# A change to a kernel

A Trainium2 kernel in raw Bass. Each change is traced through the code before it is run; then its result is given, and at the end why.

## The inputs

From the reference program:

~~~python
kernel_name = 'mk_vit_tower_postln_d1_tok_img768_r4_76e0e3'
~~~

The reference program's inputs, by name, type and shape:

~~~text
x: float32 [64, 3, 112, 112]
L0_tok_W: float32 [192, 768]
L0_attn_w_attn: float32 [192, 576]
L0_attn_b_attn: float32 [576]
L0_attn_w_proj: float32 [192, 192]
L0_attn_b_proj: float32 [192]
L0_attn_rel_emb: float32 [511, 16]
L0_ffn_Wg: float32 [8, 192]
L0_ffn_bg: float32 [8]
L0_ffn_Wqkv: float32 [576, 192]
L0_ffn_bqkv: float32 [576]
L0_ffn_Wproj: float32 [192, 192]
L0_ffn_bproj: float32 [192]
L0_ffn_A: float32 [8, 16, 192]
L0_ffn_ba: float32 [8, 16]
L0_ffn_Bm: float32 [8, 576, 16]
L0_ffn_bb: float32 [8, 576]
~~~

## The kernel

This version passes the check below. Parts that the changes do not touch are left out, as marked.

~~~python
from contextlib import ExitStack
import concourse.bass as bass
from concourse import mybir
F32 = mybir.dt.float32
BF16 = mybir.dt.bfloat16
U32 = mybir.dt.uint32
ALU = mybir.AluOpType
ACT = mybir.ActivationFunctionType
AX = mybir.AxisListType
S = 49
T = 2 * S
TILES = 32
TOK = TILES * T
NB = 128
BLOCKS = (TOK + NB - 1) // NB
E = 192
C = 96
H = 12
KX = 6
NE = 8
R = 16
ER = NE * R
PB = 64
PP = PB + S
HB = 3
HB2 = 8
AW = NB + S - 1
RING = 6 * T
LEAD = 8
XS = 5
OS = 3
VR = 6
VB = 4
SCALE = 0.25
LORA_SCALE = 2.0
EPS = 1e-5
NEG = -1e30
V0 = 384
def first_token(b):
    return NB * b
def tokens(b):
    return min(NB, TOK - NB * b)
def last_tile(b):
    return (NB * b + tokens(b) - 1) // T
def first_use(b):
    return max(0, -(-(NB * b - T + 1) // T))
def block_of(t):
    return (T * t + T - 1) // NB
CHAINS = [(1, t) for t in range(LEAD)]
# ... lines 50 to 53 left out
SLOT2 = [CHAINS.index((2, t)) for t in range(TILES)]
TAIL = SLOT1[-1] + 1
def attention_of(n):
    return CHAINS[n][0] if n < TAIL else 0
def by_slot(slots):
    return lambda n: [b for b in range(BLOCKS) if slots[b] == n]
START = [SLOT1[first_use(b)] for b in range(BLOCKS)]
DONE1 = [SLOT1[last_tile(b)] + (b == BLOCKS - 1) for b in range(BLOCKS)]
DONE2 = [SLOT2[last_tile(b)] + (b == BLOCKS - 1) for b in range(BLOCKS)]
FIRST = -3
SLOTS = max(DONE2) + 3
ROUTED = [n + 4 + (n > LEAD and attention_of(n + 5) == 2) for n in DONE1]
WORK = {n: 0.0 for n in range(-9, SLOTS)}
# ... lines 67 to 72 left out
EMBED = [max(FIRST, n - 3) for n in START]
QKV1 = [max(FIRST + 1, n - 2) for n in START]
QKV2 = [max(ROUTED[b] + 1, SLOT2[first_use(b)] - 2) for b in range(BLOCKS)]
for slots, work in ((EMBED, 13), (QKV1, 14 - 3), (QKV2, 19)):
    for n in slots:
        WORK[n] += work
def spread(slots, work, window):
    for n in slots:
        WORK[n] -= work
    best = {FIRST - 1: (0, [])}
    for b in range(BLOCKS):
        first, last = window(b)
        reached = {}
        for n in range(first, last + 1):
            cost = (WORK[n] + work) ** 2 - WORK[n] ** 2
            ways = [(c + cost + 2000 * (m == n), way + [n]) for m, (c, way) in best.items() if m <= n]
            if ways:
                reached[n] = min(ways)
        best = reached
    slots[:] = min(best.values())[1]
    for n in slots:
        WORK[n] += work
for _ in range(8):
    spread(EMBED, 13, lambda b: (max(FIRST, START[b] - 8), max(FIRST, QKV1[b] - 1)))
    spread(QKV1, 14 - 3, lambda b: (max(FIRST + 1, START[b] - 5, EMBED[b] + 1), max(FIRST + 1, START[b] - 2)))
    spread(QKV2, 19, lambda b: (ROUTED[b] + 1, max(ROUTED[b] + 1, SLOT2[first_use(b)] - 2 + (SLOT2[first_use(b)] > len(CHAINS) - 6))))
embeds = by_slot(EMBED)
turns = by_slot(QKV1)
out1 = by_slot([n + 2 for n in DONE1])
turns1 = by_slot([n + 3 for n in DONE1])
routers = by_slot(ROUTED)
qkv2s = by_slot(QKV2)
OUT2 = [n + 2 + (n + 2 in [m + 2 for m in DONE1]) for n in DONE2]
out2 = by_slot(OUT2)
norm2 = by_slot([n + (n < len(CHAINS)) for n in OUT2])
def h1_bank(n):
    return 6 if turns(n) and not qkv2s(n) else 4
def embed_bank(n):
    return 6 if turns(n) or qkv2s(n) else 5
def moves(t):
    found = []
    for s in range(2):
        at = 0
        while at < S:
            b, row = divmod(T * t + S * s + at, NB)
            k = min(NB - row, S - at)
            found.append((b, row, s, at, k))
            at += k
    return found
def moved(t):
    return 32 * sum(len(moves(u)) for u in range(t % VB, t + 1, VB))
def tiles_from(n, slots):
    return [t for t in range(TILES) if slots[block_of(t)] == n]
def attention(n):
    return CHAINS[n] if 0 <= n < len(CHAINS) else (0, 0)
def pieces(b):
    slot, n = first_token(b) % RING, tokens(b)
    head = min(n, RING - slot)
    return [(slot, 0, head)] + ([(0, head, n - head)] if n > head else [])
def build(nc, x, tok_w, w1a_in, w1b_in, add1_in, const_in, p1_in, lora_in, w2_in, b2_in, p2_in, out):
    with ExitStack() as ctx:
        def sb(name, shape, dt=F32):
            return ctx.enter_context(nc.sbuf_tensor(name, shape, dt))
        def sem(name):
            return ctx.enter_context(nc.semaphore(name))
        ps = ctx.enter_context(nc.psum_tensor("ps", [128, 8, 512], F32))
        const = sb("const", [128, 266])
        ident = const[:, 0:128]
# ... lines 141 to 146 left out
        xs = sb("xs", [128, XS, KX, NB])
# ... lines 148 to 165 left out
        class Layer:
            def __init__(self, n):
# ... lines 168 to 183 left out
                self.qk_done = sem(f"qk_done{n}")
                self.qk_ready = sem(f"qk_ready{n}")
                self.kbd_ready = sem(f"kbd_ready{n}")
                self.v_done = sem(f"v_done{n}")
                self.v_rows = sem(f"v_rows{n}")
                self.v_ready = [sem(f"v_ready{n}_{u}") for u in range(VB)]
                self.proj_done = sem(f"proj_done{n}")
                self.res_ready = sem(f"res_ready{n}")
                self.st_ready = sem(f"st_ready{n}")
                self.mv_ready = sem(f"mv_ready{n}")
                self.lnv_ready = sem(f"lnv_ready{n}")
                self.rstd_ready = sem(f"rstd_ready{n}")
                self.shift_ready = sem(f"shift_ready{n}")
                self.ln_ready = sem(f"ln_ready{n}")
        L1 = Layer(1)
        L2 = Layer(2)
        probs = [sb(f"probs{u}", [PP, H, 64]) for u in range(2)]
        pt = [sb(f"pt{u}", [PP, 6, PP]) for u in range(2)]
        mx = sb("mx", [PP, H])
        psum = sb("psum", [PP, H])
        rsum = sb("rsum", [PP, H])
        o_sb = [sb(f"o{u}", [128, E]) for u in range(OS)]
        nmax = sb("nmax", [128, BLOCKS])
        ex = sb("ex", [128, NE])
        esum = sb("esum", [128, 1])
        resum = sb("resum", [128, 1])
        top8 = sb("top8", [128, 8])
        idx8 = sb("idx8", [128, 8], U32)
# ... lines 212 to 216 left out
        scores_done = sem("scores_done")
        mx_ready = sem("mx_ready")
        sub_ready = sem("sub_ready")
        exp_ready = sem("exp_ready")
        sum_ready = sem("sum_ready")
# ... lines 222 to 237 left out
        hw_ready = sem("hw_ready")
# ... lines 239 to 242 left out
        x_loaded = [sem(f"x_loaded{u}") for u in range(XS)]
# ... lines 244 to 259 left out
        zeros_ready = sem("zeros_ready")
        block = ctx.enter_context(nc.Block())
        @block.sync
        def _(sp):
            for u in range(3):
                sp.dma_start(xs[:, 0, 2 * u:2 * u + 2], x[0, :, 2 * u:2 * u + 2]).then_inc(x0_loaded[u], 16)
            sp.dma_start(xs[:, 1], x[1]).then_inc(x_loaded[1], 16)
            sp.dma_start(w1a[:], w1a_in).then_inc(w1a_loaded, 16)
            sp.dma_start(w1b[:], w1b_in).then_inc(w1b_loaded, 16)
            sp.dma_start(add1[:], add1_in).then_inc(add1_loaded, 16)
            sp.dma_start(p1[:], p1_in).then_inc(p1_loaded, 16)
            def load_late(n):
                if n == 1:
                    sp.dma_start(lora[:], lora_in).then_inc(lora_loaded, 16)
                if n == 2:
                    sp.dma_start(w2[:], w2_in).then_inc(w2_loaded, 16)
                if n == 3:
                    sp.dma_start(b2[:], b2_in).then_inc(b2_loaded, 16)
                if n == 6:
                    sp.dma_start(p2[:], p2_in).then_inc(p2_loaded, 16)
            def place_values(L, t, slot_of):
                sp.wait_ge(v1_ready if L is L1 else L.v_rows, block_of(t) + 1)
                if t >= VB:
                    sp.wait_ge(pv_done, slot_of[t - VB] + 1)
                for b, row, s, at, k in moves(t):
                    for e in range(2):
                        sp.dma_start(L.vbd[t % VB][e * PB + at:e * PB + at + k, s].rearrange("p (u e c) -> p u e c", u=3, e=2)[:, :, e],
                                     L.vrow[b % VR][row:row + k, e * C:(e + 1) * C].rearrange("p (u c) -> p u c", u=3)).then_inc(L.v_ready[t % VB], 16)
            sp.wait_ge(zeros_ready, 2)
            for n in range(FIRST, SLOTS):
                for t in tiles_from(n - 1, QKV1):
# ... lines 291 to 294 left out
                for b in norm2(n):
                    k = tokens(b)
                    sp.wait_ge(L2.ln_ready, b + 1)
                    sp.dma_start(out[first_token(b):first_token(b) + k], o_sb[b % OS][0:k]
                                 ).then_inc(out_stored[b % OS], 16)
            for u in range(OS):
                sp.wait_ge(out_stored[u], 16 * len(range(u, BLOCKS, OS)))
        @block.gpsimd
        def _(pool):
# ... lines 304 to 315 left out
            moved_k = masks_ready, 1
            def block_diagonal(n):
                nonlocal moved_k
                layer, t = attention(n)
                if not layer:
                    return
                L, slot_of = (L1, SLOT1) if layer == 1 else (L2, SLOT2)
                pool.wait_ge(L.qk_ready, block_of(t) + 1)
                if t >= 2:
                    pool.wait_ge(scores_done, slot_of[t - 2] + 1)
                if L is L1:
                    pool.wait_ge(*upper)
                at = T * t % RING
                for e in range(2):
                    last = nc.gpsimd.tensor_scalar(L.kbd[t % 2][:, e], L.k[:, :, at:at + T], L.mask[:, e:e + 1], L.scale,
                                                   ALU.mult, ALU.mult)
                last.then_inc(L.kbd_ready, 1)
                if L is L1:
                    moved_k = L1.kbd_ready, t + 1
            def normalise(L, b, to):
                nonlocal upper
                k = tokens(b)
                pool.wait_ge(*moved_k)
                pool.wait_ge(L.rstd_ready, b + 1)
                nc.gpsimd.tensor_scalar(L.shift[0:k, b:b + 1], L.mv[0:k, b, 0:1], L.rstd[0:k, b:b + 1], -1.0,
                                        ALU.mult, ALU.mult).then_inc(L.shift_ready, 1)
                pool.wait_ge(L.shift_ready, b + 1)
                nc.gpsimd.tensor_scalar(to, L.res[b % 2][0:k], L.rstd[0:k, b:b + 1], L.shift[0:k, b:b + 1],
                                        ALU.mult, ALU.add).then_inc(L.ln_ready, 1)
                upper = L.ln_ready, b + 1
            def bias_values(b):
                nonlocal upper
                k = tokens(b)
                if b == 0:
                    pool.wait_ge(add1_loaded, 16)
                pool.wait_ge(*moved_k)
                pool.wait_ge(L1.v_rows, b + 1)
                nc.gpsimd.tensor_tensor(L1.vrow[b % VR][0:k], L1.vrow[b % VR][0:k], v_add[0:k], ALU.add
                                        ).then_inc(v1_ready, 1)
                upper = v1_ready, b + 1
            for n in (-2, -1):
                block_diagonal(n + 2)
                for b in turns(n):
                    bias_values(b)
            for n in range(SLOTS):
                for b in out1(n):
                    normalise(L1, b, h[0:tokens(b), b, :])
                for b in norm2(n):
                    if b >= OS:
                        pool.wait_ge(out_stored[b % OS], 16 * (b // OS))
                    normalise(L2, b, o_sb[b % OS][0:tokens(b)])
                block_diagonal(n + 2)
                for b in turns(n):
                    bias_values(b)
        @block.tensor
        def _(pe):
            def embed(b, bank, free, pieces=range(KX)):
                k = tokens(b)
                if free:
                    pe.wait_ge(*free)
                if b > 0:
                    pe.wait_ge(x_loaded[b % XS], 16 * ((b - 1) // XS + 1 if b % XS == 0 else b // XS + 1))
                for m in pieces:
                    if b == 0 and m % 2 == 0:
                        pe.wait_ge(x0_loaded[m // 2], 16)
                        pe.wait_ge(tokw_loaded[m // 2], 16)
                    last = nc.tensor.matmul(ps[0:k, bank, 0:E], xs[:, b % XS, m, 0:k], tokw[:, m, :],
                                            start=(m == 0), stop=(m == KX - 1))
                if m == KX - 1:
                    last.then_inc(emb_done, 1)
                return h_ready, b + 1
            def transpose_h(b, free):
                k = tokens(b)
                if free:
                    pe.wait_ge(*free)
                pe.wait_ge(h_ready, b + 1)
                if b == 0:
                    pe.wait_ge(const_loaded, 16)
                nc.tensor.transpose(ps[:, 5, 0:k], h[0:k, b, 0:128], ident[0:k, 0:k])
                nc.tensor.transpose(ps[0:64, 5, NB:NB + k], h[0:k, b, 128:E], ident[0:k, 0:k]).then_inc(htr_done, 1)
                return rest_ready, b + 1
            def project_qkv1(b, free, emptied):
# ... lines 398 to 401 left out
                def chunk(m):
                    return ps[:, 4:6, :].rearrange("p b n -> p (b n)")[:, 256 + m * NB:256 + m * NB + k]
# ... lines 404 to 416 left out
                return L1.qk_ready, b + 1
            def project_qk2(b, free):
                k, lo = tokens(b), first_token(b)
                if free:
                    pe.wait_ge(*free)
                for m in range(3):
                    cols = slice(m * 128, (m + 1) * 128)
                    nc.tensor.matmul(ps[:, 4, m * NB:m * NB + k], w2[0:C, 1, cols], h1t[0:C, 1, b % HB2, 0:k],
                                     start=True, stop=False)
                    nc.tensor.matmul(ps[:, 4, m * NB:m * NB + k], w2[:, 0, cols], h1t[:, 0, b % HB2, 0:k],
                                     start=False, stop=False)
                    last = nc.tensor.matmul(ps[:, 4, m * NB:m * NB + k], b2[:, cols], hwt[:, b % HB2, 0:k],
                                            start=False, stop=True)
                last.then_inc(L2.qk_done, 1)
                return L2.qk_ready, b + 1
            def scores(L, t, n):
                if n > 0:
                    pe.wait_ge(sub_ready, n)
                else:
                    pe.wait_ge(masks_ready, 1)
                if L is L1:
                    for half in range(2):
                        rows = slice(64 * half, 64 * half + 64)
                        nc.tensor.matmul(ps[:, half, 0:6 * S], ident2_bf[rows], causal[rows], start=True, stop=False)
                pe.wait_ge(L.kbd_ready, t + 1)
                at = T * t % RING
                for m in range(3):
                    for half in range(2):
                        for s in range(2):
                            last = nc.tensor.matmul(
                                ps[s * PB:s * PB + S, half, m * T:(m + 1) * T],
                                L.q[32 * half:32 * half + 32, m, at + s * S:at + (s + 1) * S],
                                L.kbd[t % 2][32 * half:32 * half + 32, :, m, s * S:(s + 1) * S],
                                start=(L is L2), stop=(L is L2 or m == 2))
                last.then_inc(scores_done, 1)
            def project_v(L, b, parts, free):
                k = tokens(b)
                if free:
                    pe.wait_ge(*free)
                for m, (src, w) in enumerate(parts):
                    last = nc.tensor.matmul(ps[0:k, 5, 0:E], src[:, 0:k], w[:, V0:V0 + E],
                                            start=(m == 0), stop=(m == len(parts) - 1))
                last.then_inc(L.v_done, 1)
                return L.v_rows, b + 1
            def transpose_probs(n, free):
                pf = probs[n % 2][:].rearrange("p h j -> p (h j)")
                if n > 0:
                    pe.wait_ge(yt_ready, n)
                if free:
                    pe.wait_ge(*free)
                pe.wait_ge(p_ready, n + 1)
                for half in range(2):
                    for g in range(3):
                        k = (3 * half + g) * 128
                        last = nc.tensor.transpose(ps[0:PP, 2 + half, g * PP:(g + 1) * PP], pf[:, k:k + PP],
                                                   ident[0:PP, 0:PP])
                    last.then_inc(ptr_done[half], 1)
            def weigh_values(L, t, n):
                pe.wait_ge(L.v_ready[t % VB], moved(t))
                values = L.vbd[t % VB][:].rearrange("p s (u c g) -> p s u c g", u=3, g=2)
                for half in range(2):
                    pe.wait_ge(pt_ready[half], n + 1)
                    for s in range(2):
                        for g in range(3):
                            last = nc.tensor.matmul(
                                ps[32 * g:32 * g + 32, 2, half * T + s * S:half * T + (s + 1) * S],
                                values[:, s, (3 * half + g) // 2, :, (3 * half + g) % 2],
                                pt[n % 2][:, 3 * half + g, s * PB:s * PB + S], start=True, stop=True)
                last.then_inc(pv_done, 1)
            def out_project(L, w, b, slot_of, free):
                k, lo = tokens(b), first_token(b)
                if free:
                    pe.wait_ge(*free)
                pe.wait_ge(yt_ready, slot_of[last_tile(b)] + 1)
                nc.tensor.matmul(ps[0:k, 6, 0:E], yt[0:C, 1, lo:lo + k], w[0:C, 1, :], start=True, stop=False)
                nc.tensor.matmul(ps[0:k, 6, 0:E], yt[:, 0, lo:lo + k], w[:, 0, :], start=False, stop=True
                                 ).then_inc(L.proj_done, 1)
                return L.res_ready, b + 1
            def transpose_h1(b, bank, free):
                k = tokens(b)
                if free:
                    pe.wait_ge(*free)
                pe.wait_ge(L1.ln_ready, b + 1)
                for c in range(2):
                    last = nc.tensor.transpose(ps[0:C, bank, c * NB:c * NB + k], h[0:k, b, c * C:(c + 1) * C],
                                               ident[0:k, 0:k])
                last.then_inc(h1tr_done, 1)
                return h1t_ready, b + 1
            def route(b):
                k, lo = tokens(b), first_token(b)
                if b > 0:
                    pe.wait_ge(hw_ready, b)
                pe.wait_ge(h1t_ready, b + 1)
                nc.tensor.matmul(ps[0:k, 7, 0:ER + NE], h1t[0:C, 1, b % HB2, 0:k], lora[0:C, 1, :],
                                 start=True, stop=False)
                nc.tensor.matmul(ps[0:k, 7, 0:ER + NE], h1t[0:C + 1, 0, b % HB2, 0:k], lora[:, 0, :],
                                 start=False, stop=True).then_inc(route_done, 1)
            def transpose_hw(b):
                k = tokens(b)
                pe.wait_ge(hw_ready, b + 1)
                nc.tensor.transpose(ps[0:1 + NE, 3, 128:128 + k], comb[0:k], ident[0:k, 0:k])
                nc.tensor.transpose(ps[0:ER, 3, 0:k], hw[0:k], ident[0:k, 0:k]).then_inc(hwtr_done, 1)
                return hwt_ready, b + 1
            def values2(b):
                return [(h1t[0:C, 1, b % HB2], w2[0:C, 1, :]), (h1t[:, 0, b % HB2], w2[:, 0, :]),
                        (hwt[:, b % HB2], b2[:])]
            def keep_busy(count):
                pe.wait_ge(L2.qk_ready, BLOCKS)
                for _ in range(count):
                    nc.tensor.matmul(ps[:, 4, 0:128], ident, ident, start=True, stop=True)
            LAST = len(CHAINS) - 1
            bank3 = bank4 = bank5 = bank6 = None
            for n in range(FIRST, SLOTS):
                before, u = attention(n - 1)
                for b in out1(n):
                    if b == 0:
                        pe.wait_ge(p1_loaded, 16)
                        pe.wait_ge(ones_ready, 1)
                    bank6 = out_project(L1, p1, b, SLOT1, bank6)
                bare = bool(routers(n) and not turns(n) and not qkv2s(n) and not embeds(n))
                if not bare:
                    for b in out2(n):
                        if b == 0:
                            pe.wait_ge(p2_loaded, 16)
                        if n > LAST:
                            keep_busy(2)
                        bank6 = out_project(L2, p2, b, SLOT2, bank6)
                split = bool(n <= 0 and turns(n))
                if split:
                    for b in embeds(n):
                        embed(b, 6, bank6, range(KX // 2))
                for b in turns(n):
                    bank5 = transpose_h(b, bank5)
                if split:
                    for b in embeds(n):
                        bank6 = embed(b, 6, None, range(KX // 2, KX))
                if before:
                    if n == 1:
                        pe.wait_ge(zeros_ready, 2)
                    if n == LAST:
                        keep_busy(5)
                    if n == LAST + 1:
                        keep_busy(4)
                    transpose_probs(n - 1, bank3)
                    if n >= LAST:
                        keep_busy(3)
                for b in turns1(n):
                    if h1_bank(n) == 6:
                        bank6 = transpose_h1(b, 6, bank6)
                    else:
                        bank4 = transpose_h1(b, 4, bank4)
                for b in qkv2s(n):
                    pe.wait_ge(hwt_ready, b + 1)
                    if b == 0:
                        pe.wait_ge(w2_loaded, 16)
                        pe.wait_ge(b2_loaded, 16)
                    bank5 = project_v(L2, b, values2(b), bank5)
                    bank4 = project_qk2(b, bank4)
                for b in turns(n):
                    pe.wait_ge(ht_ready, b + 1)
                    if b == 0:
                        pe.wait_ge(w1a_loaded, 16)
                        pe.wait_ge(w1b_loaded, 16)
                    bank4 = bank5 = project_qkv1(b, bank4, bank5)
                if not split:
                    for b in embeds(n):
                        if embed_bank(n) == 5:
                            bank5 = embed(b, 5, bank5)
                        else:
                            bank6 = embed(b, 6, bank6)
                if before == 1:
                    weigh_values(L1, u, n - 1)
                if before == 2:
                    weigh_values(L2, u, n - 1)
                if bare:
                    for b in out2(n):
                        if b == 0:
                            pe.wait_ge(p2_loaded, 16)
                        if n > LAST:
                            keep_busy(2)
                        bank6 = out_project(L2, p2, b, SLOT2, bank6)
                layer, t = attention(n + 1)
                fresh = bool(layer == 2 and block_of(t) in qkv2s(n))
                if layer and not fresh:
                    scores(L1 if layer == 1 else L2, t, n + 1)
                for b in routers(n):
                    bank3 = transpose_hw(b)
                for b in turns1(n):
                    if b == 0:
                        pe.wait_ge(lora_loaded, 16)
                    route(b)
                if fresh:
                    scores(L2, t, n + 1)
        @block.scalar
        def _(act):
            nc.scalar.preload_act_table_set("natural_log_exp_and_others")
            for u in range(3):
                act.dma_start(tokw[:, 2 * u:2 * u + 2], tok_w[:, 2 * u:2 * u + 2]).then_inc(tokw_loaded[u], 16)
            act.dma_start(const[:], const_in).then_inc(const_loaded, 16)
            def load_x(b):
                act.dma_start(xs[:, b % XS], x[b]).then_inc(x_loaded[b % XS], 16)
            for b in range(2, XS):
                load_x(b)
            def take_h(b, bank):
                k = tokens(b)
                act.wait_ge(emb_done, b + 1)
                nc.scalar.copy(h[0:k, b, :], ps[0:k, bank, 0:E]).then_inc(h_ready, 1)
                if b + XS < BLOCKS:
                    load_x(b + XS)
            def take_ht(b):
                k = tokens(b)
                act.wait_ge(htr_done, b + 1)
                if b >= HB:
                    act.wait_ge(L1.v_done, b - HB + 1)
                nc.scalar.copy(ht0[:, b % HB, 0, 0:k], ps[:, 5, 0:k]).then_inc(ht_ready, 1)
                for p0 in (0, 64):
                    last = nc.scalar.copy(ht0[p0:p0 + 64, b % HB, 1, 0:k], ps[0:64, 5, NB:NB + k])
                last.then_inc(rest_ready, 1)
            def take_k2(b):
                L = L2
                act.wait_ge(L.qk_done, b + 1)
                gone = last_tile(b) - RING // T
                if gone >= 0:
                    act.wait_ge(scores_done, SLOT2[gone] + 1)
                src = ps[:, 4, 0:3 * NB].rearrange("p (m n) -> p m n", m=3)
                for slot, at, k in pieces(b):
                    nc.scalar.copy(L.k[:, :, slot:slot + k], src[64:128, :, at:at + k])
            def take_q2(b):
                L = L2
                src = ps[:, 4, 0:3 * NB].rearrange("p (m n) -> p m n", m=3)
                for slot, at, k in pieces(b):
                    last = nc.scalar.activation(L.q[:, :, slot:slot + k], src[0:64, :, at:at + k], ACT.Copy,
                                                scale=SCALE)
                last.then_inc(L.qk_ready, 1)
            def exponent(n):
                act.wait_ge(sub_ready, n + 1)
                p = probs[n % 2][:, :, 0:S]
                nc.scalar.activation(p, p, ACT.Exp).then_inc(exp_ready, 1)
            def take_v(L, b, at, slot_of):
                k = tokens(b)
                act.wait_ge(L.v_done, b + 1)
                if b >= VR:
                    act.wait_ge(pv_done, slot_of[last_tile(b - VR)] + 1)
                nc.scalar.copy(L.vrow[b % VR][0:k], ps[0:k, 5, at:at + E]).then_inc(L.v_rows, 1)
            def take_pt(n):
                if n >= 2:
                    act.wait_ge(pv_done, n - 1)
                for half in range(2):
                    act.wait_ge(ptr_done[half], n + 1)
                    nc.scalar.copy(pt[n % 2][:, 3 * half:3 * half + 3, :].rearrange("p g i -> p (g i)"),
                                   ps[0:PP, 2 + half, 0:3 * PP]).then_inc(pt_ready[half], 1)
            def take_y(n, t):
                act.wait_ge(pv_done, n + 1)
                nc.scalar.copy(yt[0:C, :, T * t:T * t + T],
                               ps[0:C, 2, 0:2 * T].rearrange("p (c t) -> p c t", c=2)).then_inc(yt_ready, 1)
            def take_h1(b, bank):
                k, lo = tokens(b), first_token(b)
                act.wait_ge(h1tr_done, b + 1)
                if b >= HB2:
                    act.wait_ge(L2.qk_done, b - HB2 + 1)
                nc.scalar.copy(h1t[0:C, :, b % HB2, 0:k],
                               ps[0:C, bank, 0:2 * NB].rearrange("p (c t) -> p c t", c=2)[:, :, 0:k]
                               ).then_inc(h1t_ready, 1)
            def router_exp(b):
                k = tokens(b)
                act.wait_ge(nmax_ready, b + 1)
                nc.scalar.activation(ex[0:k], ps[0:k, 7, ER:ER + NE], ACT.Exp, bias=nmax[0:k, b:b + 1],
                                     accum_out=esum[0:k, 0:1]).then_inc(ex_ready, 1)
            def take_hw(b):
                k, lo = tokens(b), first_token(b)
                act.wait_ge(hwtr_done, b + 1)
                nc.scalar.copy(h1t[C:C + 1 + NE, 0, b % HB2, 0:k], ps[0:1 + NE, 3, 128:128 + k])
                nc.scalar.copy(hwt[:, b % HB2, 0:k], ps[0:ER, 3, 0:k]).then_inc(hwt_ready, 1)
            def inverse_deviation(L, b):
                k = tokens(b)
                act.wait_ge(L.mv_ready, b + 1)
                nc.scalar.activation(L.lnv[0:k, b:b + 1], L.mv[0:k, b, 1:2], ACT.Ln, bias=eps_col[0:k, 0:1]
                                     ).then_inc(L.lnv_ready, 1)
                act.wait_ge(L.lnv_ready, b + 1)
                nc.scalar.activation(L.rstd[0:k, b:b + 1], L.lnv[0:k, b:b + 1], ACT.Exp, scale=-0.5
                                     ).then_inc(L.rstd_ready, 1)
            for n in range(FIRST, SLOTS):
                layer, t = attention(n)
                before, u = attention(n - 1)
                for b in routers(n):
                    router_exp(b)
                for b in turns(n):
                    take_ht(b)
                if n <= 0 and turns(n):
                    for b in embeds(n):
                        take_h(b, 6)
                if before:
                    take_pt(n - 1)
                for b in turns1(n):
                    take_h1(b, h1_bank(n))
                if n == 0:
                    act.wait_ge(masks_ready, 1)
                if layer:
                    exponent(n)
                for b in norm2(n):
                    inverse_deviation(L2, b)
                for b in qkv2s(n):
                    take_v(L2, b, 0, SLOT2)
                    take_k2(b)
                    if turns(n) or embeds(n):
                        take_q2(b)
                for b in turns(n):
                    take_v(L1, b, NB, SLOT1)
                if not (n <= 0 and turns(n)):
                    for b in embeds(n):
                        take_h(b, embed_bank(n))
                if before:
                    take_y(n - 1, u)
                if not turns(n) and not embeds(n):
                    for b in qkv2s(n):
                        take_q2(b)
                for b in out1(n):
                    inverse_deviation(L1, b)
                for b in routers(n):
                    take_hw(b)
        @block.vector
        def _(dve):
            nc.vector.memset(probs[0][:], 0.0)
            for u in range(VB):
                last = nc.vector.memset(L1.vbd[u][:], 0.0)
            last.then_inc(zeros_ready, 1)
            nc.vector.memset(probs[1][:], 0.0)
            nc.vector.memset(comb[:], 1.0)
            for u in range(VB):
                last = nc.vector.memset(L2.vbd[u][:], 0.0)
            last.then_inc(zeros_ready, 1)
            nc.vector.memset(yt[C:C + 1, 0, :], 1.0)
            nc.vector.memset(h1t[C:C + 1 + NE, 0], 1.0).then_inc(ones_ready, 1)
            dve.wait_ge(zeros_ready, 2)
            dve.wait_ge(const_loaded, 16)
            dve.wait_ge(add1_loaded, 16)
            nc.vector.tensor_tensor(qk_add, qk_add, qk_bias[:, :, None].to_broadcast([128, 3, AW]), ALU.add
                                    ).then_inc(add1_ready, 1)
            dve.wait_ge(add1_ready, 1)
            score_view = ps[0:PP, 0:2, 0:6 * S].rearrange("p b (h j) -> p b h j", j=S)
            def probs_view(n):
                return probs[n % 2][:].rearrange("p (b h) j -> p b h j", b=2)[:, :, :, 0:S]
            def spread(a):
                return a[:].rearrange("p (b h) -> p b h", b=2)[:, :, :, None].to_broadcast([PP, 2, 6, S])
            def largest(n):
                dve.wait_ge(scores_done, n + 1)
                nc.vector.tensor_reduce(mx[:].rearrange("p (b h) -> p b h", b=2), score_view, AX.X, ALU.max
                                        ).then_inc(mx_ready, 1)
            def subtract(n):
                dve.wait_ge(mx_ready, n + 1)
                if n >= 2:
                    dve.wait_ge(ptr_done[1], n - 1)
                nc.vector.tensor_tensor(probs_view(n), score_view, spread(mx), ALU.subtract
                                        ).then_inc(sub_ready, 1)
            def take_qk1(b):
                dve.wait_ge(L1.qk_done, b + 1)
                dve.wait_ge(L1.v_rows, b + 1)
                gone = last_tile(b) - RING // T
                if gone >= 0:
                    dve.wait_ge(scores_done, SLOT1[gone] + 1)
                src = ps[:, 4:6, :].rearrange("p b n -> p (b n)")[:, 256:256 + 3 * NB].rearrange("p (m n) -> p m n", m=3)
                place = first_token(b) % S
                for slot, at, k in pieces(b):
                    last = nc.vector.tensor_tensor(qk1[:, :, slot:slot + k], src[:, :, at:at + k],
                                                   qk_add[:, :, place + at:place + at + k], ALU.add)
                last.then_inc(L1.qk_ready, 1)
            def sum_probs(n):
                dve.wait_ge(exp_ready, n + 1)
                nc.vector.tensor_reduce(psum[:].rearrange("p (b h) -> p b h", b=2), probs_view(n), AX.X, ALU.add
                                        ).then_inc(sum_ready, 1)
            def invert_sums(n):
                dve.wait_ge(sum_ready, n + 1)
                nc.vector.reciprocal(rsum[:], psum[:]).then_inc(rsum_ready, 1)
            def scale_probs(n):
                dve.wait_ge(rsum_ready, n + 1)
                nc.vector.tensor_tensor(probs_view(n), probs_view(n), spread(rsum), ALU.mult).then_inc(p_ready, 1)
            def add_residual(L, b):
                k = tokens(b)
                dve.wait_ge(L.proj_done, b + 1)
                if b >= 2:
                    dve.wait_ge(L.ln_ready, b - 1)
                nc.vector.tensor_tensor(L.res[b % 2][0:k], ps[0:k, 6, 0:E], h[0:k, b, :], ALU.add
                                        ).then_inc(L.res_ready, 1)
            def ln_stats(L, b):
                k = tokens(b)
                dve.wait_ge(L.res_ready, b + 1)
                nc.vector.bn_stats(L.st[0:k], L.res[b % 2][0:k]).then_inc(L.st_ready, 1)
            def ln_aggregate(L, b):
                k = tokens(b)
                dve.wait_ge(L.st_ready, b + 1)
                nc.vector.memset(L.pad[:], 0.0)
                nc.vector.bn_aggr(L.mv[0:k, b, :], L.st[0:k]).then_inc(L.mv_ready, 1)
            def router_max(b):
                k = tokens(b)
                dve.wait_ge(route_done, b + 1)
                nc.vector.tensor_reduce(nmax[0:k, b:b + 1], ps[0:k, 7, ER:ER + NE], AX.X, ALU.max,
                                        negate=True).then_inc(nmax_ready, 1)
            def combine(b):
                k = tokens(b)
# ... lines 816 to 818 left out
                nc.vector.reciprocal(resum[0:k], esum[0:k])
                nc.vector.max(top8[0:k], ex[0:k]).then_inc(router_step, 1)
                dve.wait_ge(router_step, 4 * b + 1)
                nc.vector.tensor_scalar(en[0:k], ex[0:k], resum[0:k, 0:1], LORA_SCALE, ALU.mult, ALU.mult)
                nc.vector.max_index(idx8[0:k], top8[0:k], ex[0:k]).then_inc(router_step, 1)
                dve.wait_ge(router_step, 4 * b + 2)
                nc.vector.scalar_tensor_tensor(out=pick0[0:k], in0=iota8[0:k], scalar=idx8[0:k, 0:1], in1=en[0:k],
                                               op0=ALU.is_equal, op1=ALU.mult)
                nc.vector.scalar_tensor_tensor(out=pick1[0:k], in0=iota8[0:k], scalar=idx8[0:k, 1:2], in1=en[0:k],
                                               op0=ALU.is_equal, op1=ALU.mult).then_inc(router_step, 1)
                dve.wait_ge(router_step, 4 * b + 3)
                nc.vector.tensor_tensor(comb[0:k, 1:1 + NE], pick0[0:k], pick1[0:k], ALU.add).then_inc(router_step, 1)
                dve.wait_ge(router_step, 4 * b + 4)
                nc.vector.tensor_tensor(
                    hw[0:k].rearrange("p (e r) -> p e r", e=NE),
                    ps[0:k, 7, 0:ER].rearrange("p (e r) -> p e r", e=NE),
                    comb[0:k, 1:1 + NE][:, :, None].to_broadcast([k, NE, R]), ALU.mult).then_inc(hw_ready, 1)
            for n in range(FIRST, SLOTS):
                layer, t = attention(n)
                for b in routers(n):
                    router_max(b)
                if layer:
                    largest(n)
                    subtract(n)
                for b in out1(n):
                    add_residual(L1, b)
                for b in out2(n):
                    add_residual(L2, b)
                for b in out1(n):
                    ln_stats(L1, b)
                for b in routers(n):
                    combine(b)
                for b in out1(n):
                    ln_aggregate(L1, b)
                if layer:
                    sum_probs(n)
                    invert_sums(n)
                    scale_probs(n)
                for b in out2(n):
                    ln_stats(L2, b)
                for b in out2(n):
                    ln_aggregate(L2, b)
                for b in turns(n):
                    take_qk1(b)
_INS = ['x', 'L0_tok_W', 'L0_attn_w_attn', 'L0_attn_b_attn', 'L0_attn_w_proj', 'L0_attn_b_proj', 'L0_attn_rel_emb',
        'L0_ffn_Wg', 'L0_ffn_bg', 'L0_ffn_Wqkv', 'L0_ffn_bqkv', 'L0_ffn_Wproj', 'L0_ffn_bproj', 'L0_ffn_A',
        'L0_ffn_ba', 'L0_ffn_Bm', 'L0_ffn_bb']
_OUT = ((64, 49, 192), 'float32')
def kernel(**inputs):
# ... lines 868 to 872 left out
    def zeros(*shape):
        return _np.zeros(shape, _np.float32)
# ... lines 875 to 893 left out
    for m in range(3):
        add1[64:128, m * AW:(m + 1) * AW] = _np.tile(places, (4, 1))
# ... lines 896 to 898 left out
    const[:, 128:256] = _np.tile(_np.eye(64, dtype=_np.float32), (2, 2))
# ... lines 900 to 920 left out
    for name, laid in (('x', px), ('tokw', tokw), ('w1a', w1a), ('w1b', w1b), ('add1', add1), ('const', const),
# ... lines 922 to 924 left out
        args.append(nc.dram_tensor(f"in_{name}", laid.shape, _mybir.dt.from_np(laid.dtype),
                                   kind="ExternalInput").ap())
    args.append(nc.dram_tensor("out_0", (TOK, E), _mybir.dt.from_np(_np.dtype(_OUT[1])), kind="ExternalOutput").ap())
# ... lines 928 to 931 left out
~~~

## The check

Each version is built for the chip and then run in the instruction-level simulator with its race detector on. The run must end, and the outputs must be finite and agree with the reference within bounds. A version can fail by a data race, a semaphore race, a deadlock, NaN or inf, wrong values, a read of memory that it has not written, or a refusal by the build. The simulator fills memory that was never written with NaN and refuses most reads of bytes that still belong to an earlier tile.

## Change 1, to the kernel above

~~~diff
--- before.py
+++ after.py
@@ -95,20 +95,25 @@
 for _ in range(8):
     spread(EMBED, 13, lambda b: (max(FIRST, START[b] - 8), max(FIRST, QKV1[b] - 1)))
     spread(QKV1, 14 - 3, lambda b: (max(FIRST + 1, START[b] - 5, EMBED[b] + 1), max(FIRST + 1, START[b] - 2)))
-    spread(QKV2, 19, lambda b: (ROUTED[b] + 1, max(ROUTED[b] + 1, SLOT2[first_use(b)] - 2 + (SLOT2[first_use(b)] > len(CHAINS) - 6))))
+    spread(QKV2, 19, lambda b: (ROUTED[b] + 1, max(ROUTED[b] + 1, SLOT2[first_use(b)] - 2 + (len(CHAINS) - 6 < SLOT2[first_use(b)] < len(CHAINS) - 1))))
 embeds = by_slot(EMBED)
 turns = by_slot(QKV1)
 out1 = by_slot([n + 2 for n in DONE1])
 turns1 = by_slot([n + 3 for n in DONE1])
 routers = by_slot(ROUTED)
 qkv2s = by_slot(QKV2)
-OUT2 = [n + 2 + (n + 2 in [m + 2 for m in DONE1]) for n in DONE2]
+OUT2 = [n + 2 + (n + 2 in [m + 2 for m in DONE1] + [len(CHAINS) - 2]) for n in DONE2]
 out2 = by_slot(OUT2)
 norm2 = by_slot([n + (n < len(CHAINS)) for n in OUT2])
 def h1_bank(n):
     return 6 if turns(n) and not qkv2s(n) else 4
 def embed_bank(n):
     return 6 if turns(n) or qkv2s(n) else 5
+def urgent(b):
+    return SLOT2[first_use(b)] - QKV2[b] <= 1 or b == BLOCKS - 1
+LAST = len(CHAINS) - 1
+def score_bank(n):
+    return 4 if n == LAST else 0
 def moves(t):
     found = []
     for s in range(2):
@@ -199,7 +204,7 @@
         L2 = Layer(2)
         probs = [sb(f"probs{u}", [PP, H, 64]) for u in range(2)]
         pt = [sb(f"pt{u}", [PP, 6, PP]) for u in range(2)]
-        mx = sb("mx", [PP, H])
+        mx = [sb(f"mx{u}", [PP, H]) for u in range(2)]
         psum = sb("psum", [PP, H])
         rsum = sb("rsum", [PP, H])
         o_sb = [sb(f"o{u}", [128, E]) for u in range(OS)]
@@ -266,6 +271,7 @@
             sp.dma_start(xs[:, 1], x[1]).then_inc(x_loaded[1], 16)
             sp.dma_start(w1a[:], w1a_in).then_inc(w1a_loaded, 16)
             sp.dma_start(w1b[:], w1b_in).then_inc(w1b_loaded, 16)
+            sp.dma_start(xs[:, 2], x[2]).then_inc(x_loaded[2], 16)
             sp.dma_start(add1[:], add1_in).then_inc(add1_loaded, 16)
             sp.dma_start(p1[:], p1_in).then_inc(p1_loaded, 16)
             def load_late(n):
@@ -358,13 +364,18 @@
                 for b in turns(n):
                     bias_values(b)
             for n in range(SLOTS):
+                layer, t = attention(n + 2)
+                known = bool(layer and (QKV1 if layer == 1 else QKV2)[block_of(t)] < n)
+                if known:
+                    block_diagonal(n + 2)
                 for b in out1(n):
                     normalise(L1, b, h[0:tokens(b), b, :])
                 for b in norm2(n):
                     if b >= OS:
                         pool.wait_ge(out_stored[b % OS], 16 * (b // OS))
                     normalise(L2, b, o_sb[b % OS][0:tokens(b)])
-                block_diagonal(n + 2)
+                if not known:
+                    block_diagonal(n + 2)
                 for b in turns(n):
                     bias_values(b)
         @block.tensor
@@ -431,7 +442,11 @@
                 return L2.qk_ready, b + 1
             def scores(L, t, n):
                 if n > 0:
-                    pe.wait_ge(sub_ready, n)
+                    if n == LAST:
+                        pe.wait_ge(L2.qk_ready, BLOCKS)
+                        pe.wait_ge(L2.v_rows, BLOCKS)
+                    else:
+                        pe.wait_ge(sub_ready, n)
                 else:
                     pe.wait_ge(masks_ready, 1)
                 if L is L1:
@@ -444,7 +459,7 @@
                     for half in range(2):
                         for s in range(2):
                             last = nc.tensor.matmul(
-                                ps[s * PB:s * PB + S, half, m * T:(m + 1) * T],
+                                ps[s * PB:s * PB + S, score_bank(n) + half, m * T:(m + 1) * T],
                                 L.q[32 * half:32 * half + 32, m, at + s * S:at + (s + 1) * S],
                                 L.kbd[t % 2][32 * half:32 * half + 32, :, m, s * S:(s + 1) * S],
                                 start=(L is L2), stop=(L is L2 or m == 2))
@@ -521,10 +536,9 @@
                 return [(h1t[0:C, 1, b % HB2], w2[0:C, 1, :]), (h1t[:, 0, b % HB2], w2[:, 0, :]),
                         (hwt[:, b % HB2], b2[:])]
             def keep_busy(count):
-                pe.wait_ge(L2.qk_ready, BLOCKS)
+                pe.wait_ge(hw_ready, BLOCKS)
                 for _ in range(count):
-                    nc.tensor.matmul(ps[:, 4, 0:128], ident, ident, start=True, stop=True)
-            LAST = len(CHAINS) - 1
+                    nc.tensor.matmul(ps[:, 7, 0:128], ident, ident, start=True, stop=True)
             bank3 = bank4 = bank5 = bank6 = None
             for n in range(FIRST, SLOTS):
                 before, u = attention(n - 1)
@@ -541,7 +555,7 @@
                         if n > LAST:
                             keep_busy(2)
                         bank6 = out_project(L2, p2, b, SLOT2, bank6)
-                split = bool(n <= 0 and turns(n))
+                split = bool(n <= 1 and turns(n))
                 if split:
                     for b in embeds(n):
                         embed(b, 6, bank6, range(KX // 2))
@@ -560,6 +574,8 @@
                     transpose_probs(n - 1, bank3)
                     if n >= LAST:
                         keep_busy(3)
+                    if n == LAST - 1:
+                        scores(L2, attention(LAST)[1], LAST)
                 for b in turns1(n):
                     if h1_bank(n) == 6:
                         bank6 = transpose_h1(b, 6, bank6)
@@ -570,8 +586,11 @@
                     if b == 0:
                         pe.wait_ge(w2_loaded, 16)
                         pe.wait_ge(b2_loaded, 16)
+                    if urgent(b):
+                        bank4 = project_qk2(b, bank4)
                     bank5 = project_v(L2, b, values2(b), bank5)
-                    bank4 = project_qk2(b, bank4)
+                    if not urgent(b):
+                        bank4 = project_qk2(b, bank4)
                 for b in turns(n):
                     pe.wait_ge(ht_ready, b + 1)
                     if b == 0:
@@ -597,7 +616,7 @@
                         bank6 = out_project(L2, p2, b, SLOT2, bank6)
                 layer, t = attention(n + 1)
                 fresh = bool(layer == 2 and block_of(t) in qkv2s(n))
-                if layer and not fresh:
+                if layer and not fresh and n + 1 < LAST:
                     scores(L1 if layer == 1 else L2, t, n + 1)
                 for b in routers(n):
                     bank3 = transpose_hw(b)
@@ -615,12 +634,13 @@
             act.dma_start(const[:], const_in).then_inc(const_loaded, 16)
             def load_x(b):
                 act.dma_start(xs[:, b % XS], x[b]).then_inc(x_loaded[b % XS], 16)
-            for b in range(2, XS):
-                load_x(b)
             def take_h(b, bank):
                 k = tokens(b)
                 act.wait_ge(emb_done, b + 1)
                 nc.scalar.copy(h[0:k, b, :], ps[0:k, bank, 0:E]).then_inc(h_ready, 1)
+                if b == 0:
+                    for late in range(3, XS):
+                        load_x(late)
                 if b + XS < BLOCKS:
                     load_x(b + XS)
             def take_ht(b):
@@ -702,7 +722,7 @@
                     router_exp(b)
                 for b in turns(n):
                     take_ht(b)
-                if n <= 0 and turns(n):
+                if n <= 1 and turns(n):
                     for b in embeds(n):
                         take_h(b, 6)
                 if before:
@@ -711,25 +731,31 @@
                     take_h1(b, h1_bank(n))
                 if n == 0:
                     act.wait_ge(masks_ready, 1)
-                if layer:
+                if layer and n < LAST:
                     exponent(n)
                 for b in norm2(n):
                     inverse_deviation(L2, b)
                 for b in qkv2s(n):
-                    take_v(L2, b, 0, SLOT2)
+                    if not urgent(b):
+                        take_v(L2, b, 0, SLOT2)
                     take_k2(b)
-                    if turns(n) or embeds(n):
+                    if turns(n) or embeds(n) or urgent(b):
                         take_q2(b)
+                    if urgent(b):
+                        take_v(L2, b, 0, SLOT2)
                 for b in turns(n):
                     take_v(L1, b, NB, SLOT1)
-                if not (n <= 0 and turns(n)):
+                if not (n <= 1 and turns(n)):
                     for b in embeds(n):
                         take_h(b, embed_bank(n))
                 if before:
                     take_y(n - 1, u)
+                if n == LAST - 1:
+                    exponent(LAST)
                 if not turns(n) and not embeds(n):
                     for b in qkv2s(n):
-                        take_q2(b)
+                        if not urgent(b):
+                            take_q2(b)
                 for b in out1(n):
                     inverse_deviation(L1, b)
                 for b in routers(n):
@@ -753,20 +779,22 @@
             nc.vector.tensor_tensor(qk_add, qk_add, qk_bias[:, :, None].to_broadcast([128, 3, AW]), ALU.add
                                     ).then_inc(add1_ready, 1)
             dve.wait_ge(add1_ready, 1)
-            score_view = ps[0:PP, 0:2, 0:6 * S].rearrange("p b (h j) -> p b h j", j=S)
+            def score_view(n):
+                at = score_bank(n)
+                return ps[0:PP, at:at + 2, 0:6 * S].rearrange("p b (h j) -> p b h j", j=S)
             def probs_view(n):
                 return probs[n % 2][:].rearrange("p (b h) j -> p b h j", b=2)[:, :, :, 0:S]
             def spread(a):
                 return a[:].rearrange("p (b h) -> p b h", b=2)[:, :, :, None].to_broadcast([PP, 2, 6, S])
             def largest(n):
                 dve.wait_ge(scores_done, n + 1)
-                nc.vector.tensor_reduce(mx[:].rearrange("p (b h) -> p b h", b=2), score_view, AX.X, ALU.max
+                nc.vector.tensor_reduce(mx[n % 2][:].rearrange("p (b h) -> p b h", b=2), score_view(n), AX.X, ALU.max
                                         ).then_inc(mx_ready, 1)
             def subtract(n):
                 dve.wait_ge(mx_ready, n + 1)
                 if n >= 2:
                     dve.wait_ge(ptr_done[1], n - 1)
-                nc.vector.tensor_tensor(probs_view(n), score_view, spread(mx), ALU.subtract
+                nc.vector.tensor_tensor(probs_view(n), score_view(n), spread(mx[n % 2]), ALU.subtract
                                         ).then_inc(sub_ready, 1)
             def take_qk1(b):
                 dve.wait_ge(L1.qk_done, b + 1)
@@ -837,13 +865,17 @@
                 layer, t = attention(n)
                 for b in routers(n):
                     router_max(b)
-                if layer:
+                if layer and n < LAST:
                     largest(n)
                     subtract(n)
+                if n == LAST - 1:
+                    largest(LAST)
+                    subtract(LAST)
                 for b in out1(n):
                     add_residual(L1, b)
-                for b in out2(n):
-                    add_residual(L2, b)
+                if n != LAST:
+                    for b in out2(n):
+                        add_residual(L2, b)
                 for b in out1(n):
                     ln_stats(L1, b)
                 for b in routers(n):
@@ -854,6 +886,9 @@
                     sum_probs(n)
                     invert_sums(n)
                     scale_probs(n)
+                if n == LAST:
+                    for b in out2(n):
+                        add_residual(L2, b)
                 for b in out2(n):
                     ln_stats(L2, b)
                 for b in out2(n):
~~~

### Trace

1. Hunks in order.
- QKV2 window: the extra slot is dropped for blocks whose first layer 2 tile is in the last chain. OUT2 shifts one slot where it would be 62.
- New `urgent`, module-level `LAST`, and `score_bank` (banks 4 and 5 for the last chain, 0 and 1 otherwise).
- `mx` becomes two buffers.
- `x[2]` is loaded from SP. `x[3]` and `x[4]` are loaded from ACT after `take_h(0)`.
- Pool: `block_diagonal(n + 2)` may run before the normalise calls.
- PE: scores of LAST get other waits and banks and move earlier within slot LAST-1. `keep_busy` moves to bank 7 with a wait on `hw_ready`. The split embed extends to n = 1. Urgent blocks do qk before v.
- ACT: matching order for urgent blocks, split at n = 1, and `exponent(LAST)` in slot LAST-1.
- DVE: `largest` and `subtract` of LAST in slot LAST-1, and the L2 residual in slot LAST after `scale_probs`.

2. Numbers. T = 98 and TOK = 3136, so BLOCKS = 25. With 32 tiles per layer there are 64 chains, so LAST = 63. The lines that build CHAINS are partly left out. LEAD = 8 with alternation after it puts layer 1 tile 31 at slot 54 or 55, and the tail is layer 2: SLOT2[28..31] = 60..63.

3. x loads. Does block 2 still match its count? `x_loaded[2]` gets 16 from SP. Block 7's load comes on ACT after `emb_done` 3, which follows PE's wait for that 16, so the increments are separated. Blocks 3, 4 and 5 are issued once `emb_done >= 1` holds. Slot 0 of `xs` is free by then, and `embed(3)` comes after `embed(0)` on PE. No cycle.

4. Split at n = 1. Could two embeds share bank 6 half-finished? QKV1 starts -2, -1, 0, 1 for blocks 0..3, and EMBED has distinct slots because a shared slot costs 2000. At n = 1 at most block 4 is embedded. out1 begins at slot 3 (DONE1[0] = 1), so bank 6 has no other user. ACT copies `take_ht`, then `take_h(b, 6)`, then `take_pt(0)`. PE issues transpose_h, the second half and transpose_probs in the same order. Consistent.

5. When is block 24 projected? `scores(L2, ..., LAST)` at slot 62 needs `L2.qk_ready` and `L2.v_rows` at 25, so QKV2[24] must be at most 61. first_use(24) = ceil(2975/98) = 31, and SLOT2[31] = 63. The condition `< len(CHAINS) - 1` is 63 < 63, false, so the bound is 61. The lower bound is ROUTED[24] + 1 = SLOT1[31] + 1 + 4 + 1, which is 61 for slot 55 and 60 for slot 54. The `attention_of` term is 0 past TAIL. A SLOT1[31] of 56 would give 62 and a hang, but LEAD = 8 with alternation does not give it. The hidden CHAINS lines leave a small doubt.

6. Waits around scores(63). `kbd_ready` 32 comes from Pool at n = 61. That needs `qk_ready` 25 (ACT slot 61) and `scores_done >= SLOT2[29] + 1 = 62`, issued by PE in slot 60. Pool's norm2(61) needs out2(60) results. `v_rows` 25 needs `pv_done >= SLOT2[24] + 1 = 57`. None waits on slot 62. scores(62) is issued at the end of slot 61 because 62 < 63, and slot 62 skips the ordinary call, so `scores_done` counts once per chain.

7. Banks 4 and 5. Is another access open? ACT's bank 4 reads end with `qk_ready` 25, and bank 5 reads with `v_rows` 25. turns1 ends by slot 59, embeds earlier, and keep_busy has left bank 4. DVE reads after `scores_done` 64, and PE does not use the banks again. Closed.

8. Never-written rows. `score_view(63)` covers partitions 0..112, while scores fill 0..48 and 64..112, columns 0..293. Partitions 49..63 in bank 4 hold `project_qk2` output, columns 0..383. In bank 5, columns 0..191 hold `project_v` output, and columns 192..319 come from the layer 1 values that `take_v(L1, b, NB, ...)` reads for full blocks. The writing lines of project_qkv1 are hidden, but the reader fixes the range. The Trainium skill's PSUM page says `first_mm` clears bits and not data, so these bytes stay finite. Subtracting the row maximum and taking exp stays in 0..1, and `weigh_values` reads only columns `s * PB : s * PB + S`. No NaN and no effect.

9. Probs and mx. subtract(63) writes probs[1], last read by transpose_probs(61). It waits `ptr_done[1] >= 62`, and PE issues that transpose before scores(63). exponent(63) waits `sub_ready` 64, after exponent(62), so `exp_ready` counts in order. sum_probs(62) waits for 63, reached by exponent(62). largest(63) uses mx[1], while subtract(62) reads mx[0]. psum is rewritten by sum_probs(63) after scale_probs(62) was issued behind `rsum_ready` 63, so its reader has finished. rsum is rewritten behind `sum_ready` 64. Safe.

10. Urgent order. take_h1(b) waits only for `L2.qk_done >= b - 7`, yet project_v of block b-8 may now follow that increment. Can h1t be overwritten while it is read? take_h1(b) also waits `h1tr_done` b+1. For b = 24, the transpose is at DONE1 + 3, about slot 59, and QKV2[16] is at most SLOT2[20] - 2 = 46. In a middle case the distance is about 13 slots. project_v(b-8) is thus earlier on PE, and the TensorE page states that matmuls complete in program order. hwt is ordered likewise by `hwtr_done`. This closes by PE order, not by the qk semaphore.

11. Urgent on ACT: qk_done, k, q, then v, matching PE's qk then v. The late loop has `if not urgent(b)`, so `take_q2` runs exactly once. A following project_qkv1 still waits on both bank returns.

12. Pool reorder. `known` requires the projection in a slot below n. The `scores_done` wait is for slot n at most, issued by PE in slot n-1, which needs only earlier normalises. The L1 call still waits `upper`, and normalise afterwards waits the updated `moved_k`, so the chain of waits is whole in either order.

13. OUT2. `+` binds before `in`, so the lists join. DONE2[21] = 60 gives 63, and blocks 22, 23, 24 give 64, 65, 66, with SLOTS = 67. norm2(64) holds blocks 21 and 22. They use o_sb[0] and o_sb[1]; `out_stored[0] >= 112` matches seven earlier stores. add_residual(22) waits `ln_ready` 21 (block 20, slot 62). add_residual(23) in slot 65 waits 22, given by Pool in slot 64. Residual 21 at slot 63 runs after scale_probs(63), whose exponent ran in slot 62. PE's out_project(22) waits res_ready 22. No cycle.

14. keep_busy. Bank 7's last DVE read increments `hw_ready` to 25. The ACT read of it feeds `ex`, which combine consumes; its first waits are hidden. ident is fp32 and loaded. Legal.

15. Every traced place closes. The riskiest access is scores(63) into banks 4 and 5, closed by `pe.wait_ge(L2.qk_ready, BLOCKS)` and `pe.wait_ge(L2.v_rows, BLOCKS)`, with QKV2[24] at 61 or below. The remaining doubt is the hidden chain order, which would show as a hang. The forecast is a pass.

Verdict before the run: it passes the check (chance of passing: 88 in 100).

### Result

The version passed the check. It also gave the right result on a Trainium2 chip.

## Why change 1 passed

A near version failed with a data race:

~~~text
RaceCondition: Single-core race (core 0)
WRITE(mx) without proper synchronization with prior op READ(mx) which is DVE instruction #765, but this WRITE is only synchronized with DVE instructions through #764.
Prior Instruction I-8203 : DVE TensorTensor wait:S[ptr_done1]>=61 out=[dt.float32@probs0_set:[[768, 113], [64, 12], [1, 49]]] in=[dt.float32@ps_set:[[4096, 113], [512, 2], [1, 294]], dt.float32@mx_set:[[12, 113], [1, 12], [0, 49]]] op=AluOpType.subtract  update:S[sub_ready]++1
[cut]
~~~

From that version to this one:

~~~diff
--- before.py
+++ after.py
@@ -205,5 +205,5 @@
         probs = [sb(f"probs{u}", [PP, H, 64]) for u in range(2)]
         pt = [sb(f"pt{u}", [PP, 6, PP]) for u in range(2)]
-        mx = sb("mx", [PP, H])
+        mx = [sb(f"mx{u}", [PP, H]) for u in range(2)]
         psum = sb("psum", [PP, H])
         rsum = sb("rsum", [PP, H])
@@ -789,5 +789,5 @@
             def largest(n):
                 dve.wait_ge(scores_done, n + 1)
-                nc.vector.tensor_reduce(mx[:].rearrange("p (b h) -> p b h", b=2), score_view(n), AX.X, ALU.max
+                nc.vector.tensor_reduce(mx[n % 2][:].rearrange("p (b h) -> p b h", b=2), score_view(n), AX.X, ALU.max
                                         ).then_inc(mx_ready, 1)
             def subtract(n):
@@ -795,5 +795,5 @@
                 if n >= 2:
                     dve.wait_ge(ptr_done[1], n - 1)
-                nc.vector.tensor_tensor(probs_view(n), score_view(n), spread(mx), ALU.subtract
+                nc.vector.tensor_tensor(probs_view(n), score_view(n), spread(mx[n % 2]), ALU.subtract
                                         ).then_inc(sub_ready, 1)
             def take_qk1(b):
~~~

The easiest break was in the Vector engine's slot 62. That slot now issues `largest(62)`, `subtract(62)`, `largest(63)` and `subtract(63)` in a row.

In the passing kernel, `pe.wait_ge(sub_ready, n)` stood before every `scores` with n > 0. The `scores_done` wait of `largest(n)` therefore implied that `subtract(n - 1)` had finished reading `mx`. Change 1 replaces this wait at LAST = 63 with `L2.qk_ready` and `L2.v_rows`, so `scores_done` 64 no longer implies `sub_ready` 63.

With one `mx`, the near version raced. The message's reader waits `ptr_done1>=61` and writes `probs0`, so it is `subtract(62)`. The WRITE(mx) is synchronized only through #764, one short of that reader, #765; it is likely `largest(63)`.

`mx[n % 2]` makes `largest(63)` write `mx[1]`, last read by `subtract(61)`. `scores(62)` still waits for `sub_ready` 62, and its `scores_done` 63 gates `largest(62)`, so that read is ordered. The scores are separate too: chain 62 uses banks 0 and 1, chain 63 uses 4 and 5.

The deciding rule, that issue order on the Vector queue does not order this write after the read, comes from the message. Whether the single buffer would harm a chip was not run.

The trace in hindsight. The forecast was right. Step 9 decided it with "largest(63) uses mx[1], while subtract(62) reads mx[0]". It left out the earlier reader of `mx[1]`, `subtract(61)`, and no step says that the removed `sub_ready` wait had protected `mx`.

Step 10's "at most SLOT2[20] - 2 = 46" holds only if `SLOT1[31]` is 55. With 54, which step 2 leaves open, `SLOT2[20]` is 49 and the bound is 47; the conclusion stands.

Steps 2, 5 and 10 rested on the left-out CHAINS lines, step 8 partly on `project_qkv1`, and step 14 on `combine`. The pass settles step 5's doubt about a hang, since the run ended.

To carry over. When a change drops a cross-engine wait for one iteration and moves that iteration next to its predecessor on the Vector engine, list every scratch buffer which that wait protected from being overwritten. For each, name the last reader and the semaphore that still orders it, or give the two iterations separate buffers.
